# A change to a kernel

A Trainium2 kernel in raw Bass. Each change is traced through the code before it is run; then its result is given, and at the end why.

## The inputs

From the reference program:

~~~python
kernel_name = 'mk_flamingo_gated_d2_seqx_r8_1b9f37'
~~~

The reference program's inputs, by name, type and shape:

~~~text
x: float32 [16, 128, 256]
ctx_1024: float32 [16, 128, 128]
mask_BxS2_bf1: bool [16, 128]
g_xattn: float32 [2]
g_ffn: float32 [2]
L0_xattn_Wq: float32 [256, 2048]
L0_xattn_Wk: float32 [128, 2048]
L0_xattn_Wv: float32 [128, 2048]
L0_xattn_Wo: float32 [2048, 256]
L0_xattn_gq: float32 [128]
L0_xattn_gk: float32 [128]
L0_ffn_gate_W_packed: int32 [2048, 128]
L0_ffn_gate_scales: float32 [2048, 8]
L0_ffn_up_W_packed: int32 [2048, 128]
L0_ffn_up_scales: float32 [2048, 8]
L0_ffn_down_W_packed: int32 [256, 1024]
L0_ffn_down_scales: float32 [256, 64]
L1_xattn_Wq: float32 [256, 2048]
L1_xattn_Wk: float32 [128, 1024]
L1_xattn_Wv: float32 [128, 1024]
L1_xattn_Wo: float32 [2048, 256]
L1_ffn_W_router: float32 [8, 256]
L1_ffn_W_sgate: float32 [1, 256]
L1_ffn_Ws_gate_up: float32 [256, 1408]
L1_ffn_Ws_down: float32 [704, 256]
L1_ffn_We_gate_up: float32 [8, 256, 352]
L1_ffn_We_down: float32 [8, 176, 256]
~~~

## The kernel

This version passes the check below. Parts that the changes do not touch are left out, as marked.

~~~python
from contextlib import ExitStack
import concourse.bass as bass
from concourse import mybir
F32 = mybir.dt.float32
F32R = mybir.dt.float32r
I32 = mybir.dt.int32
U8 = mybir.dt.uint8
F8 = mybir.dt.float8e3
ALU = mybir.AluOpType
ACT = mybir.ActivationFunctionType
AX = mybir.AxisListType
P = 128
B = 16
D = 256
KD = D // P
H = 16
GB = 4
G = B // GB
N = GB * P
QH = 4
NQ = H // QH
EPS = 1e-5
MASKED = -float(2 ** 100)
SKV = 8
# ... lines 25 to 28 left out
def f32(ap):
    return ap.bitcast(F32)
class Core:
    def __init__(self, nc, ctx):
        self.nc, self.ctx = nc, ctx
        self.x = self.sb("x_sb", [P, B, D])
        self.ident = self.sb("ident", [P, P])
        self.gates = self.sb("gates", [P, 4])
        self.half = self.sb("half", [P, 16])
        self.bn, self.mv, self.rstd = self.sb("bn", [P, GB, 6]), self.sb("mv", [P, 7, GB]), self.sb("rstd", [P, GB])
        self.bank = [ctx.enter_context(nc.psum_tensor(f"bank{i}", [P, N], F32)) for i in range(8)]
        self.sems = []
        self.x_loaded = self.sem("x_loaded_first"), self.sem("x_loaded_rest")
    def sem(self, name):
        self.sems.append(self.nc.alloc_semaphore(name))
        return self.sems[-1]
# ... lines 45 to 48 left out
    def sb(self, name, shape, dt=F32):
        return self.ctx.enter_context(self.nc.sbuf_tensor(name, shape, dt))
# ... lines 51 to 58 left out
class TokenNorm:
    def __init__(self, nc, core, name, tiles=None):
        self.nc, self.core = nc, core
        self.bn, self.mv, self.rstd = tiles or (core.bn, core.mv, core.rstd)
        self.stats_ready, self.halves_ready, self.moments_ready, self.rstd_ready = self.sems = [
            core.sem(f"{n}_{name}") for n in ("stats_ready", "halves_ready", "moments_ready", "rstd_ready")]
    def statistics(self, dve, m):
        for b in range(GB):
            self.batch_statistics(m, b)
        self.moments(dve, m)
# ... lines 69 to 83 left out
    def root(self, pool, m):
        pool.wait_ge(self.moments_ready, m + 1)
        self.nc.gpsimd.tensor_tensor(self.rstd[:, :], self.mv[:, 1, :], self.core.half[:, 0:GB], ALU.pow).then_inc(self.rstd_ready, 1)
# ... lines 87 to 92 left out
        last = self.nc.vector.tensor_scalar(xn[:, b, :], flat(self.core.x[:, bass.ds(m * GB + b, 1), :]), self.mv[:, 0, b:b + 1],
                                            self.rstd[:, b:b + 1], ALU.subtract, ALU.mult)
# ... lines 95 to 98 left out
def flat(ap):
    return ap.rearrange("p a b -> p (a b)")
class EarlyWeights:
    def __init__(self, nc, core, offset, a):
        def at(name, shape, first):
            return nc.alloc_sbuf_tensor_at(name, shape, F32, offset=offset + 4 * first)
        self.v, self.k, self.o = at("v_early", [P, SKV * P], 0), at("k_early", [P, SKV * P], SKV * P), at("o_early", [P, H, D], 2 * SKV * P)
        self.ctx = at("ctx_early", [P, B, P], 2 * SKV * P + H * D)
        self.loaded = {n: core.sem(f"{n}_early_loaded") for n in "vkoc"}
        self.a = a
    def load(self, sp):
        a = self.a
        sp.dma_start(self.v[:, :], a["L1_xattn_Wv"]).then_inc(self.loaded["v"], 16)
# ... lines 112 to 222 stand in the diff
        Q0 C0 Rp1 T1 Q1 Kr2 S3 Qv0 Kr3 Sm2 Ch0 KN0 QT0 Cl0 Th1 Qv1 KH0 Qq0 W2 EX2 Sm3 QTc0 Tl1 Q2 R2 Qr0 EX3 C1
        Rp2 Qq1 QT1 Qv2 Q3 Ch1 R3 Qr1 T2 QTc1 Cl1 Qv3 Qq2 Qr2 KT0 Th2 KH1 Tl2 CT0 KTc0 W3 KH2 KT1 Rp3 QT2 C2 Qq3
        KH3 LNA0 KTc1 E0 QTc2 Ch2 E1 T3 KT2 Th3 KTc2 KT3 KTc3 Qp0 Qp1 Qp2 Cl2 QT3 Tl3 QTc3 LNB0 C3 Qr3 Ch3
        CT1 Cl3 Qp3 CN0 S4 Sm4"""
    only = {"LNA": 2, "LNB": 2, "X": 3, "CT": 2, "CN": NQ - 1, "E": NQ}
    order = []
    for word in text.split():
# ... lines 230 to 233 left out
def second_order():
    early = {(0, 0): "LA0", (0, 1): "LA1", (0, 2): "PL0", (0, 3): "E0 E1", (1, 0): "NA0", (1, 1): "NA1", (1, 2): "LB0", (1, 3): "LB1", (2, 0): "LB2",
# ... lines 236 to 240 left out
                 (1, 3): "NB2 NB3", (2, 0): "NX0 NX1", (2, 1): "RT0 RL0", (2, 2): "RS0", (2, 3): "RQ0"}
    final = """
        T0 Th0 Tl0 W0 EX1 S2 R1 Rp1 Sm2 C0 Ch0 Cl0 EA2 RQ1
# ... lines 244 to 249 stand in the diff
        if k + i // GB < G * NQ:
            order.extend((group, name, i % GB, j + 1) for name in names.split())
    def project(i, k):
        group, j = divmod(k - 1, NQ)
        if k < G * NQ:
            order.extend((group, name, i, j) for name in ("Q", "Qc"))
    def beside(words, g, routed):
        for word in words.split():
            name, i = word[:-1], int(word[-1])
            if name in ROUTE:
                if routed >= 0:
                    order.append((routed + 1, name, i, NQ - 1))
            elif name in NEXT:
                if g + 1 < G:
# ... lines 264 to 276 stand in the diff
    for k in range(G * NQ - 1):
        g, q = divmod(k, NQ)
        routed = g - 1 if q else g - 2
        for i in range(GB):
# ... lines 281 to 288 left out
            heads("Sm", i + 2, k)
            heads("C Ch Cl", i, k)
            beside(" ".join(w for w in behind.get((q, i), "").split() if w[:-1] != "SC"), g, routed)
# ... lines 292 to 297 stand in the diff
            order.append((G - 1, name, i, NQ - 1))
        elif name in ("SH", "XF", "WB", "E"):
            order.append((G - 1, name, i, NQ))
        else:
            heads(name, i, G * NQ - 1)
    return order
ROUTE = ("SR", "NA", "NM", "NB", "NX", "RT", "RL", "RS", "RQ", "RK", "PL", "SC")
# ... lines 305 to 310 stand in the diff
    def each(j, *names):
        return [(name, i, j) for i in range(4) for name in names]
    pre = NQ - 1
# ... lines 314 to 324 left out
    last = [s for j in range(1, NQ) for s in quad_order(j)
            if s[0] not in NEXT and not (j == NQ - 1 and s[0] in PROJ) and s[2] < NQ]
    last += [("LNF", 0, NQ)] + each(NQ, "W") + [("E", 0, NQ), ("E", 1, NQ)]
    return {"start": start, "first": first, "body": body, "last": last}
def with_weights(order, behind):
    out = []
    for name, i, j in order:
        out.append((name, i, j))
# ... lines 333 to 339 stand in the diff
        def sb(name, shape, dt=F32):
            return ctx.enter_context(nc.sbuf_tensor(f"{name}_a{L}", shape, dt))
        def pair(name, shape):
            return [sb(f"{name}_{p}", shape, F32R) for p in ("hi", "lo")]
        sems = {}
        def sem(name):
            if name not in sems:
                sems[name] = core.sem(f"{name}_a{L}")
            return sems[name]
# ... lines 349 to 354 left out
        ctx_raw = sb("ctx_raw", [P, GB, P])
# ... lines 356 to 360 left out
        if L == 0:
            q_tok = sb("q_tok", [P, 2, QH * P])
            q_sq = sb("q_sq", [P, 2, QH * P])
            k_raw = sb("k_raw", [P, GB, QH * P])
# ... lines 365 to 378 left out
        root = float(P) ** -0.5
        def out_of(b):
            return out_bank[b // 2][:, b % 2 * D:(b % 2 + 1) * D]
        def quads(g, j):
            return g * NQ + j
        def nth(per, m, i):
            return m * per + (i + 1)
        def round_of(name, g, j):
            if name in PROJ:
                return quads(g, j + 1)
            if name in NEXT:
                return g + 1
            if name in ROUTE:
# ... lines 392 to 398 stand in the diff
        filled = {n: sem(f"{n.lower()}_filled") for n in per if n not in ROUTE and n != "XF" and (L == 0 or n not in WEIGHTS)}
        released = {"X": sem("x_split"), "CT": sem("ct_split"), "K": sem("k_copied"), "KT": sem("kt_copied"),
                    "Q": sem("q_tok_copied" if L == 0 else "q_copied"), "QT": sem("q_copied")}
        if L == 0:
# ... lines 403 to 405 left out
            for part, order in orders.items():
                ring = [s for s in order if s[0] in RING]
                shift = len(ring) % 2 if part == "start" else 0
                rings[part] = ring, {s: (n + shift) % 2 for n, s in enumerate(ring)}
# ... lines 410 to 415 stand in the diff
        def walk(emit):
            if L == 0:
                for s in orders["start"]:
# ... lines 419 to 429 left out
        def bank_of(part, g, name, i, j):
# ... lines 431 to 433 left out
            return proj_bank[flat_ring.index((g, *fill)) % 2] if (g, *fill) in flat_ring else None
        @block.sync
        def _(sp):
# ... lines 437 to 442 stand in the diff
                    return slice(t * QH * P, (t + 1) * QH * P)
                def tokens(m):
                    own = slice(m * GB, (m + 1) * GB)
                    sp.dma_start(core.x[:, own, :], a["x"][own].rearrange("b s d -> s b d")).then_inc(core.x_loaded[m > 0], 16)
                def keys_of(t):
                    sp.dma_start(w["k_raw"][:, columns(t)], a["L0_xattn_Wk"][:, columns(t)]).then_inc(sem(f"wk_loaded{t}"), 16)
                def queries_of(t):
                    sp.dma_start(w["q_raw"][:, :, columns(t)], a["L0_xattn_Wq"].rearrange("(k p) n -> p k n", p=P)[:, :, columns(t)]).then_inc(sem(f"wq_loaded{t}"), 16)
# ... lines 451 to 457 left out
                sp.dma_start(w["v_raw"][:, :], a["L0_xattn_Wv"]).then_inc(sem("wv_loaded"), 16)
                sp.dma_start(w["o_raw"][:, :, :], a["L0_xattn_Wo"].rearrange("(h d) e -> d h e", d=P)).then_inc(sem("wo_loaded"), 16)
                for t in range(2, NQ):
                    keys_of(t)
                    queries_of(t)
                for m in range(1, G):
                    tokens(m)
# ... lines 465 to 470 stand in the diff
                sp.wait_ge(sem("cn_ready"), g)
                load(g)
            sp.wait_ge(filled["Q"], 4 * G * NQ)
# ... lines 474 to 478 left out
        def _(pe):
            def bank_free(part, g, step):
# ... lines 481 to 490 left out
                if at >= 2:
                    before, gb = ring, g
                elif part == "first":
                    before, gb = rings["start"][0], -1
                else:
                    before, gb = rings["body"][0], g - 1
# ... lines 497 to 499 left out
            def step(part, g, name, i, j):
# ... lines 501 to 503 left out
                if name in ROUTE:
                    router.tensor_step(pe, name, m, i, bank if name in RING else None)
                    return
# ... lines 507 to 512 stand in the diff
                    for b in range(GB):
                        last = nc.tensor.transpose(bank[:, b * P:(b + 1) * P], xn[:, b, i * P:(i + 1) * P], core.ident[:, :])
                elif name == "VT":
# ... lines 516 to 518 left out
                        last = nc.tensor.transpose(bank[:, a_ * P:(a_ + 1) * P], w["v_raw"][:, (4 * i + a_) * P:(4 * i + a_ + 1) * P], core.ident[:, :])
# ... lines 520 to 524 left out
                        last = nc.tensor.matmul(bank[:, h % 2 * D:(h % 2 + 1) * D], w["v_t"][:, h, :], w["o_raw"][:, h, :], start=True, stop=True)
# ... lines 526 to 532 left out
                elif name == "K":
                    if i % 2 == 0:
                        pe.wait_ge(sem("ct_split"), nth(2, g + (j + 1) // NQ, i // 2))
# ... lines 536 to 539 left out
                    last = three_pass(nc, bank[:, :], [c[:, i, :] for c in ct], [k[:, cols] for k in w["k"]], True, True)
                elif name == "Q":
                    if i == 0:
# ... lines 543 to 548 stand in the diff
                        last = three_pass(nc, bank[:, :], [a[:, k, i * P:(i + 1) * P] for a in xt], [a[:, k, cols] for a in w["q"]],
                                          k == 0, k == KD - 1)
                    for k in range(KD if L == 1 else 0):
# ... lines 552 to 557 left out
                elif name == "QT":
                    pe.wait_ge(sem("q_tok_copied"), nth(4, m, i))
                    for h in range(QH):
                        last = nc.tensor.transpose(bank[:, h * P:(h + 1) * P], q_tok[:, i % 2, h * P:(h + 1) * P], core.ident[:, :])
                elif name == "S":
                    if i == 0:
# ... lines 564 to 569 stand in the diff
                        keys = w["ctx_t"][:, bass.ds(batch * P, P)]
                    for h in range(QH):
                        last = nc.tensor.matmul(bank[:, h * P:(h + 1) * P], q[:, j % 2, h, i * P:(i + 1) * P],
# ... lines 573 to 611 left out
                last.then_inc(filled[name], 1)
# ... lines 613 to 615 left out
        def _(act):
            def step(part, g, name, i, j):
                m = round_of(name, g, j)
                fill = DRAINED.get(name, name)
# ... lines 620 to 625 stand in the diff
                    act.wait_ge(sem("s_filled"), 4 * G * NQ)
                    gate_up.weights_hi(act, i)
                if name in ("X", "CT", "KTc", "Qc", "QTc", "VTc", "VOc"):
                    act.wait_ge(filled[fill], nth(per[fill], m, i))
                if name == "X":
                    nc.scalar.activation(xt[0][:, i, :], bank[:, :], ACT.Copy).then_inc(sem("x_hi_ready"), 1)
                elif name == "CT":
                    nc.scalar.activation(flat(ct[0][:, 2 * i:2 * i + 2, :]), bank[:, 0:2 * P], ACT.Copy).then_inc(sem("ct_hi_ready"), 1)
                elif name == "WK":
                    act.wait_ge(sem(f"wk_loaded{i}"), 16)
                    cols = slice(i * QH * P, (i + 1) * QH * P)
                    nc.scalar.activation(w["k"][0][:, cols], w["k_raw"][:, cols], ACT.Copy).then_inc(sem("wk_hi"), 1)
                elif name == "WQ":
                    act.wait_ge(sem(f"wq_loaded{i}"), 16)
                    cols = slice(i * QH * P, (i + 1) * QH * P)
                    nc.scalar.activation(w["q"][0][:, :, cols], w["q_raw"][:, :, cols], ACT.Copy).then_inc(sem("wq_hi"), 1)
                elif name == "VTc":
                    nc.scalar.activation(flat(w["v_t"][:, 4 * i:4 * i + 4, :]), bank[:, :], ACT.Copy).then_inc(sem("vt_copied"), 1)
                elif name == "VOc":
                    nc.scalar.activation(flat(w["vo"][0][:, 2 * i:2 * i + 2, :]), bank[:, :], ACT.Copy).then_inc(sem("vo_hi"), 1)
# ... lines 646 to 664 left out
                elif name in ("EX", "EA"):
                    act.wait_ge(sem("bias_ready"), nth(4, m, i))
                    for h in range(QH) if L == 0 else range(1) if name == "EA" else range(1, QH):
                        scale = q_r[:, j % 2, i, h:h + 1] if L == 0 else root
                        last = nc.scalar.activation(probs[:, i % 2, h, :], s_bank[i % 2][:, h * P:(h + 1) * P] if L == 0 else scores[:, i % 2, h, :], ACT.Exp,
                                                    bias=nbias[:, i % 2, h:h + 1], scale=scale, accum_out=den[:, i % 2, h:h + 1])
                    if name == "EX":
                        last.then_inc(sem("exp_done"), 1)
                elif name == "Th":
                    act.wait_ge(sem("t_filled"), nth(4, m, i))
                    nc.scalar.activation(pt[0][:, :], t_bank[:, :], ACT.Copy).then_inc(sem("pt_hi_ready"), 1)
                elif name == "Ch":
                    act.wait_ge(sem("c_filled"), nth(4, m, i))
                    nc.scalar.activation(flat(pc[0][:, j % 2, i, :, :]), c_bank[:, :], ACT.Copy).then_inc(sem("pc_hi_ready"), 1)
                elif name == "CN":
# ... lines 680 to 685 left out
                    nc.scalar.activation(flat(cn[0][:, :, :]), flat(src[:, :, :]), ACT.Copy).then_inc(sem("cn_hi_ready"), 1)
# ... lines 687 to 689 left out
        def _(dve):
            def step(part, g, name, i, j):
                m = round_of(name, g, j)
                fill = DRAINED.get(name, name)
# ... lines 694 to 699 stand in the diff
                    gate_up.weights_lo(dve, i)
                elif name == "LNF":
                    norm_after.statistics(dve, 0)
                elif name == "LNA":
                    if L == 0:
                        dve.wait_ge(core.x_loaded[part != "start"], 16 if part == "start" else 16 * (G - 1))
                    norm.statistics(dve, m)
                elif name == "LNB":
                    norm.normalise(dve, m, xn, sem("xn_ready"))
# ... lines 709 to 712 left out
                elif name == "LB":
                    norm.normalise_batch(dve, m, i, xn, sem("xn_ready"))
                elif name == "X":
                    dve.wait_ge(sem("x_hi_ready"), nth(2, m, i))
                    nc.vector.tensor_tensor(xt[1][:, i, :], bank[:, :], f32(xt[0][:, i, :]), ALU.subtract).then_inc(sem("x_split"), 1)
                elif name == "CT":
                    dve.wait_ge(sem("ct_hi_ready"), nth(2, m, i))
                    hi, lo = (flat(c[:, 2 * i:2 * i + 2, :]) for c in ct)
# ... lines 721 to 729 left out
                elif name == "VOc":
                    dve.wait_ge(sem("vo_hi"), i + 1)
                    hi, lo = (flat(v[:, 2 * i:2 * i + 2, :]) for v in w["vo"])
# ... lines 733 to 768 left out
                            last = nc.vector.tensor_tensor_reduce(scores[:, i % 2, h, :], s_bank[i % 2][:, h * P:(h + 1) * P], w["bias"][:, batch * P:(batch + 1) * P],
                                                                  1.0, -3.0e38, ALU.add, ALU.max, nmax[:, i % 2, h:h + 1])
# ... lines 771 to 785 left out
                elif name == "Cl":
                    dve.wait_ge(sem("pc_hi_ready"), nth(4, m, i))
                    hi, lo = (flat(c[:, j % 2, i, :, :]) for c in pc)
                    nc.vector.tensor_tensor(lo, c_bank[:, :], f32(hi), ALU.subtract).then_inc(sem("pc_ready"), 1)
                elif name == "CM":
                    dve.wait_ge(sem("ctx_loaded"), m * 16 + 16)
                    mask = w["mask_col"][:, bass.ds(m * GB, GB)].unsqueeze(2).to_broadcast([P, GB, P])
                    nc.vector.tensor_tensor(cm[:, :, :], ctx_raw[:, :, :], mask, ALU.mult).then_inc(sem("ctx_masked"), 1)
                elif name == "CN":
                    dve.wait_ge(sem("cn_hi_ready"), m + 1)
                    src = ctx_raw if L == 0 else cm
                    nc.vector.tensor_tensor(flat(cn[1][:, :, :]), flat(src[:, :, :]), f32(flat(cn[0][:, :, :])),
                                            ALU.subtract).then_inc(sem("cn_ready"), 1)
                elif name == "E":
                    dve.wait_ge(sem("w_done"), g * H + (H if L == 0 or g < G - 1 else H - QH + 2 * i + 2))
# ... lines 801 to 803 left out
                    nc.vector.scalar_tensor_tensor(out=here, in0=out_bank[i][:, :], scalar=core.gates[:, L:L + 1], in1=here,
                                                   op0=ALU.mult, op1=ALU.add).then_inc(sem("out_read"), 1)
# ... lines 806 to 809 left out
        @block.gpsimd
        def _(pool):
# ... lines 812 to 817 stand in the diff
                elif name in ("LNA", "LM"):
                    norm.root(pool, m)
                elif name == "Rp":
                    pool.wait_ge(sem("rden_ready"), nth(4, m, i))
                    scale = rden[:, i % 2, :].unsqueeze(2).to_broadcast([P, QH, P])
                    nc.gpsimd.tensor_tensor(probs[:, i % 2, :, :], probs[:, i % 2, :, :], scale, ALU.mult).then_inc(sem("probs_scaled"), 1)
# ... lines 824 to 827 left out
                elif name == "KH":
# ... lines 829 to 831 left out
                    nc.gpsimd.tensor_tensor(keys, keys, scale, ALU.mult).then_inc(sem("kh_ready"), 1)
                elif name == "WK" and i >= 2:
                    pool.wait_ge(sem("wk_hi"), i + 1)
                    cols = slice(i * QH * P, (i + 1) * QH * P)
                    nc.gpsimd.tensor_tensor(w["k"][1][:, cols], w["k_raw"][:, cols], f32(w["k"][0][:, cols]), ALU.subtract).then_inc(sem("wk_split"), 1)
# ... lines 837 to 855 left out
def flamingo(nc, a, out):
    with ExitStack() as whole:
        core = Core(nc, whole)
        early, packed = None, None
        shared_space = (nc.sbuf_base + 31) // 32 * 32
        for layer in range(2):
            gate_up = None
            norm, router = TokenNorm(nc, core, f"a{layer}"), None
            if layer == 0:
                norm_ffn = TokenNorm(nc, core, "f0")
            else:
                whole.enter_context(nc.sbuf_tensor("router_space", [P, ROUTER_SPACE // 4], F32))
                router = Router(nc, core, a, shared_space)
            home = (nc.sbuf_base + 31) // 32 * 32
            with ExitStack() as ctx:
                def pair(name, shape):
                    return [ctx.enter_context(nc.sbuf_tensor(f"{name}_{p}{layer}", shape, F32R)) for p in ("hi", "lo")]
                def sb(name, shape, dt=F32):
                    return ctx.enter_context(nc.sbuf_tensor(f"{name}{layer}", shape, dt))
# ... lines 875 to 882 left out
                else:
                    w = {"vo": pair("wvo", [P, H, D])}
                    gate_up = SharedFront(nc, core, router)
                    w["q"], w["xt"] = pair("wq", [P, KD, H * P]), pair("xt_a", [P, KD, N])
                    w["ctx_t"] = sb("ctx_t", [P, B * P])
                    w["bias"] = sb("bias", [P, B * P])
# ... lines 889 to 902 stand in the diff
                early = EarlyWeights(nc, core, shared_space, a)
                feed_forward(nc, core, early, norm_ffn, packed)
                core.recycle_semaphores(list(early.loaded.values()))
class PackedWeights:
# ... lines 907 to 909 left out
    def __init__(self, nc, core, a, offset):
        self.nc, self.a = nc, a
        def at(name, shape, dt=F32):
            tile = nc.alloc_sbuf_tensor_at(f"{name}_dq", shape, dt, offset=self.end)
            self.end += 4 * int(shape[1] if len(shape) == 2 else shape[1] * shape[2] * shape[3])
            return tile
        self.end = offset
        self.words = at("words", [P, NF0 // P, 3, P], I32)
        self.scale_raw = at("scale_raw", [P, 3 * P])
        self.scale = at("scale", [P, NF0 // P, 3, 8])
        self.loaded = core.sem("packed_loaded")
    def load(self, sp):
        a = self.a
        def rows(v):
            return v.rearrange("(t p) c -> p t c", p=P)
        for m, name in enumerate(("gate", "up")):
            sp.dma_start(self.words[:, :, m, :], rows(a[f"L0_ffn_{name}_W_packed"])).then_inc(self.loaded, 16)
            sp.dma_start(self.scale_raw[:, m * P:(m + 1) * P].rearrange("p (t c) -> p t c", c=8), rows(a[f"L0_ffn_{name}_scales"])).then_inc(self.loaded, 16)
        for e in range(KD):
            sp.dma_start(self.words[:, :, 2, e * (P // 2):(e + 1) * (P // 2)],
                         a["L0_ffn_down_W_packed"][e * P:(e + 1) * P].rearrange("p (t c) -> p t c", c=P // 2)).then_inc(self.loaded, 16)
        sp.dma_start(self.scale_raw[:, 2 * P:3 * P].rearrange("p (e c) -> p e c", e=KD),
                     a["L0_ffn_down_scales"].rearrange("(e p) c -> p e c", p=P)).then_inc(self.loaded, 16)
    LOADS = 7
class SharedFront:
    def __init__(self, nc, core, router):
        self.nc, self.core, self.router = nc, core, router
        offset = (nc.sbuf_base + 31) // 32 * 32
        def at(name, shape, *kinds):
            tiles = [nc.alloc_sbuf_tensor_at(f"{name}_{view}", shape, dt, offset=self.end) for view, dt in kinds]
            self.end += 4 * shape[1] * shape[2]
            return tiles
        self.end = offset
        self.ws_raw, ws_lo = at("ws", [P, KD, 2 * I_SH], ("raw", F32), ("lo", F32R))
        self.we_raw, self.we_lo = at("we", [P, KD, 2 * E * I_MOE], ("raw", F32), ("lo", F32R))
        self.ws = at("ws", [P, KD, 2 * I_SH], ("hi", F32R)) + [ws_lo]
        self.xt_space = self.end
        self.xt = at("xt", [P, G, KD * N], ("hi", F32R)) + at("xt", [P, G, KD * N], ("lo", F32R))
        self.loaded, self.ws_hi, self.ws_split = core.sem("gate_up_loaded"), core.sem("ws_hi"), core.sem("ws_split")
        self.filled, self.x_hi_ready, self.released = core.sem("x_filled_f1"), core.sem("x_hi_ready_f1"), core.sem("x_released_f1")
    def load(self, dma, a):
        shared = a["L1_ffn_Ws_gate_up"].rearrange("(k c) n -> c k n", c=P)
        for half in range(2):
            dma.dma_start(self.ws_raw[:, :, half * FULL:(half + 1) * FULL], shared[:, :, half * I_SH:half * I_SH + FULL]).then_inc(self.loaded, 16)
            dma.dma_start(self.ws_raw[:, :, 2 * FULL + half * REST:2 * FULL + (half + 1) * REST],
                          shared[:, :, half * I_SH + FULL:(half + 1) * I_SH]).then_inc(self.loaded, 16)
        for k in range(KD):
            dma.dma_start(self.we_raw[:, k, :].rearrange("p (e n) -> p e n", e=E),
                          a["L1_ffn_We_gate_up"][:, k * P:(k + 1) * P, :].rearrange("e c n -> c e n")).then_inc(self.loaded, 16)
# ... lines 959 to 982 left out
def feed_forward(nc, core, early, norm, packed):
    NT = NF0 // P
    LAG = 2
    with ExitStack() as ctx:
        def sb(name, shape, dt=F32):
            return ctx.enter_context(nc.sbuf_tensor(f"{name}_f0", shape, dt))
        def pair(name, shape):
            return [sb(f"{name}_{p}", shape, F32R) for p in ("hi", "lo")]
        sems = {}
        def sem(name):
            if name not in sems:
                sems[name] = core.sem(f"{name}_f0")
            return sems[name]
# ... lines 996 to 1032 left out
        orders = {"start": start, "body": group_order(True, True), "last": group_order(True, False)}
        per = {"X": 2, "DG": NT, "DD": NT}
        filled = {n: sem(f"{n.lower()}_filled") for n in per}
        released = {n: sem(f"{n.lower()}_released") for n in filled}
        rings = {}
        for part, order in orders.items():
# ... lines 1039 to 1055 left out
        with nc.Block() as block:
            @block.sync
            def _(sp):
                sp.wait_ge(sem("value_ready"), 2 * NT)
                early.load(sp)
            @block.tensor
            def _(pe):
                def bank_free(part, g, step):
                    ring, slots = rings[part]
                    k = ring.index(step)
                    if k >= 2 or part != "start":
                        before, gb = (ring, g) if k >= 2 else (rings["body"][0], g - 1)
# ... lines 1068 to 1115 left out
            def _(act):
# ... lines 1117 to 1142 left out
            def _(dve):
# ... lines 1144 to 1147 left out
                def step(part, g, name, i, groups):
# ... lines 1149 to 1176 left out
                    elif name == "DG":
                        dve.wait_ge(sem("dg_hi_ready"), i + 1)
                        hi, lo = (v[:, :, :, i * P:(i + 1) * P] for v in gu)
# ... lines 1180 to 1223 left out
DUP = 64
# ... lines 1225 to 1231 left out
        self.nc, self.core, self.a, self.end = nc, core, a, offset
# ... lines 1233 to 1239 left out
        def sem(name):
            return core.sem(f"{name}_r")
        self.pay_space = offset
        self.pay = at("pay", [P, B, PAY])
        self.before, self.ones = at("before", [P, P], F32R), at("ones", [P, P], F32R)
# ... lines 1245 to 1257 left out
        self.norm = TokenNorm(nc, core, "f1", (at("bn", [P, GB, 6]), at("mv", [P, 7, GB]), at("rstd", [P, GB])))
# ... lines 1259 to 1263 left out
        self.loaded, self.normed = sem("loaded"), sem("normed")
        self.filled = {n: sem(f"{n.lower()}_filled") for n in ("SR", "NX", "RT", "RK")}
        self.released = {n: sem(f"{n.lower()}_released") for n in ("SR", "NX", "RT", "RK")}
# ... lines 1267 to 1271 left out
    def load(self, sp):
        sp.dma_start(self.raw[0:1, :], self.a["L1_ffn_W_sgate"]).then_inc(self.loaded, 16)
        sp.dma_start(self.raw[1:NF, :], self.a["L1_ffn_W_router"]).then_inc(self.loaded, 16)
# ... lines 1275 to 1311 left out
    def scalar_step(self, act, name, m, i, bank):
        nc = self.nc
        if name == "SR":
            act.wait_ge(self.filled["SR"], 1)
            nc.scalar.activation(flat(self.weights[:, :, :]), bank[:, 0:KD * NF], ACT.Copy).then_inc(self.released["SR"], 1)
        elif name == "NX":
            act.wait_ge(self.filled["NX"], 2 * m + i + 1)
            if m and i == 0:
                act.wait_ge(self.filled["RT"], m)
            nc.scalar.activation(self.tokens[:, i, :], bank[:, :], ACT.Copy).then_inc(self.released["NX"], 1)
        elif name == "RL":
            act.wait_ge(self.shifted_ready, m + 1)
            nc.scalar.activation(flat(self.expd[:, :, :]), flat(self.shifted[:, :, :]), ACT.Exp).then_inc(self.exp_ready, 1)
# ... lines 1325 to 1392 left out
        nc, before, tri, base = self.nc, self.before, self.tri, self.base
# ... lines 1394 to 1421 left out
    def sem(name):
        if name not in sems:
            sems[name] = core.sem(f"{name}_f1")
        return sems[name]
# ... lines 1426 to 1509 left out
    order = steps("NA 3 0", "NA 3 1", "NA 3 2", "NA 3 3", "NM 3")
# ... lines 1511 to 1523 left out
    filled = {"X": gate_up.filled, "XT": sem("xt_filled"), **router.filled}
# ... lines 1525 to 1872 left out
    def _(pool):
        for step in order:
            name, arg = step[0], step[1:]
            if name in ROUTE:
                router.gpsimd_step(pool, *routing(step))
            elif name == "DN":
                j, = arg
                pool.wait_ge(sem("dest_ready"), j + 1)
                pool.wait_ge(sem("y_ready"), j + 1)
                router.scatter(y_sb[:, j % 3, :], dest[:, j:j + 1], rows_out[:, :], sem(f"y_sent{j % 3}"))
# ... lines 1883 to 1903 left out
~~~

## The check

Each version is built for the chip and then run in the instruction-level simulator with its race detector on. The run must end, and the outputs must be finite and agree with the reference within bounds. A version can fail by a data race, a semaphore race, a deadlock, NaN or inf, wrong values, a read of memory that it has not written, or a refusal by the build. The simulator fills memory that was never written with NaN and refuses most reads of bytes that still belong to an earlier tile. The race detector takes semaphore waits and drains, with what follows from them, as order. Queue order serves between TensorE's matmuls and transposes, except in the row-tile case below; on another engine it does not order a compute instruction's write after an earlier compute instruction's read, whatever the distance. It also counts as data races, when nothing orders them, two engines on one PSUM bank and 32-partition quadrant, reads included; two matmuls from different row tiles of one tiling mode into one bank and quadrant; and two Pool instructions in which different Q7 cores both read or both write the same 16 partitions, the cores being counted from each operand's start partition. A wait on an engine's compute instruction covers its earlier compute instructions. Most reads of SBUF or PSUM bytes last written under another tensor's name are refused, padding included.

## Change 1, to the kernel above

~~~diff
--- before.py
+++ after.py
@@ -112,111 +112,102 @@
         sp.dma_start(self.k[:, :], a["L1_xattn_Wk"]).then_inc(self.loaded["k"], 16)
         sp.dma_start(self.ctx[:, :, :], a["ctx_1024"].rearrange("b s c -> s b c")).then_inc(self.loaded["c"], 16)
         sp.dma_start(self.o[:, :, :], a["L1_xattn_Wo"].rearrange("(h d) e -> d h e", d=P)).then_inc(self.loaded["o"], 16)
-def prepare_second(nc, core, Wq, w, a, early, norm):
-    kv, rep = SKV, H // SKV
-    nq_t, nk_t, nv_t = KD * H // 4, kv // 4, kv // 4
-    with ExitStack() as ctx:
+class SecondWeights:
+    PER = {"UV": SKV // 4, "UK": SKV // 4, "UC": G, "UQ": H // 2, "UO": H // 2, "UM": H // 2}
+    RELEASED = {"UO": "products_split", "UM": "products_split"}
+    def __init__(self, nc, core, a, w, early, ctx):
         def sb(name, shape, dt=F32):
             return ctx.enter_context(nc.sbuf_tensor(f"{name}_p1", shape, dt))
         def sem(name):
             return core.sem(f"{name}_p1")
-        q_raw = sb("q_raw", [P, KD, H * P])
-        k_raw, v_raw, o_raw, ctx_raw = early.k, early.v, early.o, early.ctx
-        v_t = sb("v_t", [P, kv, P])
-        loaded_q = [sem(f"loaded_q{k}") for k in range(KD)]
-        loaded_k, loaded_v, loaded_o = (early.loaded[n] for n in "kvo")
-        filled, hi_done, drained, split_done = (sem(n) for n in ("bank_filled", "hi_done", "transposes_drained", "split_done"))
-        q_t = sb("q_t", [P, H, KD, P])
-        k_t = sb("k_t", [P, kv, P])
-        maskrow, maskcol8 = sb("maskrow", [P, B * P], U8), sb("maskcol8", [P, B], U8)
-        loaded_c, loaded_m = early.loaded["c"], sem("loaded_m")
-        units = [("v_t", i) for i in range(nv_t)] + [("k_t", i) for i in range(nk_t)]
-        units += [("ctx", i) for i in range(G)] + [("vo", i) for i in range(H // 2)]
-        units += [("q_t", i) for i in range(nq_t)] + [("m", i) for i in range(KD * H // 4)]
-        def is_product(n):
-            return units[n][0] in ("vo", "m")
-        def before(n):
-            return sum(is_product(k) == is_product(n) for k in range(n))
-        with nc.Block() as block:
-            @block.sync
-            def _(sp):
-                for k in range(KD):
-                    sp.dma_start(q_raw[:, k, :], Wq[k * P:(k + 1) * P]).then_inc(loaded_q[k], 16)
-                sp.dma_start(maskrow[:, :], a["mask_BxS2_bf1"].rearrange("b s -> (b s)").partition_broadcast(P)).then_inc(loaded_m, 16)
-                with nc.allow_non_contiguous_dma("2 KB of mask, transposed"):
-                    sp.dma_start(maskcol8[:, :], a["mask_BxS2_bf1"].rearrange("b s -> s b")).then_inc(loaded_m, 16)
-            @block.gpsimd
-            def _(pool):
-                norm.root(pool, 0)
-            @block.tensor
-            def _(pe):
-                for n, (kind, i) in enumerate(units):
-                    out = core.bank[n % 8]
-                    if n >= 8:
-                        pe.wait_ge(split_done if is_product(n - 8) else drained, before(n - 8) + 1)
-                    if kind == "v_t":
-                        pe.wait_ge(loaded_v, 16)
-                        for a in range(4):
-                            last = nc.tensor.transpose(out[:, a * P:(a + 1) * P], v_raw[:, (4 * i + a) * P:(4 * i + a + 1) * P], core.ident[:, :])
-                    elif kind == "q_t":
-                        for s in loaded_q:
-                            pe.wait_ge(s, 16)
-                        for a in range(4):
-                            h, k = divmod(4 * i + a, KD)
-                            last = nc.tensor.transpose(out[:, a * P:(a + 1) * P], q_raw[:, k, h * P:(h + 1) * P], core.ident[:, :])
-                    elif kind == "k_t":
-                        pe.wait_ge(loaded_k, 16)
-                        for a in range(4):
-                            last = nc.tensor.transpose(out[:, a * P:(a + 1) * P], k_raw[:, (4 * i + a) * P:(4 * i + a + 1) * P], core.ident[:, :])
-                    elif kind == "ctx":
-                        pe.wait_ge(loaded_c, 16)
-                        for a in range(4):
-                            last = nc.tensor.transpose(out[:, a * P:(a + 1) * P], ctx_raw[:, 4 * i + a, :], core.ident[:, :])
-                    elif kind == "vo":
-                        if i == 0:
-                            pe.wait_ge(loaded_o, 16)
-                            pe.wait_ge(drained, nv_t)
-                        for a in range(2):
-                            h = 2 * i + a
-                            last = nc.tensor.matmul(out[:, a * D:(a + 1) * D], v_t[:, h // rep, :], o_raw[:, h, :], start=True, stop=True)
-                    else:
-                        pe.wait_ge(drained, nv_t + nk_t + G + i + 1)
-                        for a in range(4):
-                            h, k = divmod(4 * i + a, KD)
-                            last = nc.tensor.matmul(out[:, a * P:(a + 1) * P], q_t[:, h, k, :], k_t[:, h // rep, :], start=True, stop=True)
-                    last.then_inc(filled, 1)
-            def target(kind, i, part):
-                if kind == "vo":
-                    return flat(w["vo"][part][:, 2 * i:2 * i + 2, :])
-                return w["q"][part].rearrange("p k (h c) -> p h k c", c=P)[:, 2 * i:2 * i + 2, :, :]
-            def bank_view(n, kind):
-                return core.bank[n % 8][:, :].rearrange("p (h k c) -> p h k c", h=2, k=KD) if kind == "m" else core.bank[n % 8][:, :]
-            @block.scalar
-            def _(act):
-                for n, (kind, i) in enumerate(units):
-                    act.wait_ge(filled, n + 1)
-                    if kind == "v_t":
-                        nc.scalar.activation(flat(v_t[:, 4 * i:4 * i + 4, :]), core.bank[n % 8][:, :], ACT.Copy).then_inc(drained, 1)
-                    elif kind == "q_t":
-                        nc.scalar.activation(q_t[:, 2 * i:2 * i + 2, :, :].rearrange("p h k c -> p (h k c)"), core.bank[n % 8][:, :], ACT.Copy).then_inc(drained, 1)
-                    elif kind == "ctx":
-                        nc.scalar.activation(w["ctx_t"][:, i * N:(i + 1) * N], core.bank[n % 8][:, :], ACT.Copy).then_inc(drained, 1)
-                    elif kind == "k_t":
-                        nc.scalar.activation(flat(k_t[:, 4 * i:4 * i + 4, :]), core.bank[n % 8][:, :], ACT.Copy).then_inc(drained, 1)
-                    else:
-                        nc.scalar.activation(target(kind, i, 0), bank_view(n, kind), ACT.Copy).then_inc(hi_done, 1)
-            @block.vector
-            def _(dve):
-                norm.statistics(dve, 0)
-                dve.wait_ge(loaded_m, 32)
-                nc.vector.tensor_scalar(w["bias"][:, :], maskrow[:, :], 1.0, -MASKED, ALU.subtract, ALU.mult)
-                nc.vector.tensor_copy(w["mask_col"][:, :], maskcol8[:, :])
-                for n, (kind, i) in enumerate(units):
-                    if not is_product(n):
-                        continue
-                    dve.wait_ge(hi_done, before(n) + 1)
-                    nc.vector.tensor_tensor(target(kind, i, 1), bank_view(n, kind), f32(target(kind, i, 0)),
-                                            ALU.subtract).then_inc(split_done, 1)
+        self.nc, self.core, self.a, self.w, self.early = nc, core, a, w, early
+        self.q_raw = sb("q_raw", [P, KD, H * P])
+        self.v_t = sb("v_t", [P, SKV, P])
+        self.q_t = sb("q_t", [P, H, KD, P])
+        self.k_t = sb("k_t", [P, SKV, P])
+        self.maskrow, self.maskcol8 = sb("maskrow", [P, B * P], U8), sb("maskcol8", [P, B], U8)
+        self.loaded_q, self.loaded_m = sem("loaded_q"), sem("loaded_m")
+        self.filled, self.products_hi, self.products_split, self.copied = (sem(n) for n in ("unit_filled", "products_hi", "products_split", "transposes_copied"))
+    def place(self, order):
+        self.units = [(name, i) for _, name, i, _ in order if name in self.PER]
+        self.count = {}
+        for unit in self.units:
+            kind = unit[0] in self.RELEASED
+            self.count[unit] = 1 + sum((u[0] in self.RELEASED) == kind for u in self.count)
+        self.products = sum(u[0] in self.RELEASED for u in self.units)
+    def bank(self, name, i):
+        banks = self.core.bank[0:2] + self.core.bank[4:8]
+        return banks[self.units.index((name, i)) % len(banks)]
+    def load(self, sp):
+        nc, a = self.nc, self.a
+        sp.dma_start(self.q_raw[:, :, :], a["L1_xattn_Wq"].rearrange("(k p) n -> p k n", p=P)).then_inc(self.loaded_q, 16)
+        sp.dma_start(self.maskrow[:, :], a["mask_BxS2_bf1"].rearrange("b s -> (b s)").partition_broadcast(P)).then_inc(self.loaded_m, 16)
+        with nc.allow_non_contiguous_dma("2 KB of mask, transposed"):
+            sp.dma_start(self.maskcol8[:, :], a["mask_BxS2_bf1"].rearrange("b s -> s b")).then_inc(self.loaded_m, 16)
+    def made(self, engine, unit):
+        engine.wait_ge(self.products_split if unit[0] in self.RELEASED else self.copied, self.count[unit])
+    def tensor_step(self, pe, name, i):
+        nc, core, out = self.nc, self.core, self.bank(name, i)
+        n = self.units.index((name, i))
+        if n >= 6:
+            self.made(pe, self.units[n - 6])
+        if name == "UO":
+            if i == 0:
+                pe.wait_ge(self.early.loaded["o"], 16)
+            if i % 4 == 0:
+                self.made(pe, ("UV", i // 4))
+            for h in (2 * i, 2 * i + 1):
+                last = nc.tensor.matmul(out[:, h % 2 * D:(h % 2 + 1) * D], self.v_t[:, h * SKV // H, :], self.early.o[:, h, :], start=True, stop=True)
+        elif name == "UM":
+            if i % 4 == 0:
+                self.made(pe, ("UK", i // 4))
+            self.made(pe, ("UQ", i))
+            for a in range(4):
+                h, k = divmod(4 * i + a, KD)
+                last = nc.tensor.matmul(out[:, a * P:(a + 1) * P], self.q_t[:, h, k, :], self.k_t[:, h * SKV // H, :], start=True, stop=True)
+        else:
+            if i == 0:
+                pe.wait_ge(self.loaded_q if name == "UQ" else self.early.loaded[{"UV": "v", "UK": "k", "UC": "c"}[name]], 16)
+            for a in range(4):
+                n = 4 * i + a
+                if name == "UQ":
+                    source = self.q_raw[:, n % KD, n // KD * P:(n // KD + 1) * P]
+                elif name == "UC":
+                    source = self.early.ctx[:, n, :]
+                else:
+                    source = (self.early.v if name == "UV" else self.early.k)[:, n * P:(n + 1) * P]
+                last = nc.tensor.transpose(out[:, a * P:(a + 1) * P], source, core.ident[:, :])
+        last.then_inc(self.filled, 1)
+    def product(self, name, i, part, bank):
+        if name == "UO":
+            return flat(self.w["vo"][part][:, 2 * i:2 * i + 2, :]), bank[:, :]
+        return (self.w["q"][part].rearrange("p k (h c) -> p h k c", c=P)[:, 2 * i:2 * i + 2, :, :],
+                bank[:, :].rearrange("p (h k c) -> p h k c", h=2, k=KD))
+    def scalar_step(self, act, name, i):
+        nc, bank = self.nc, self.bank(name, i)
+        act.wait_ge(self.filled, self.units.index((name, i)) + 1)
+        if name in self.RELEASED:
+            target, source = self.product(name, i, 0, bank)
+            nc.scalar.activation(target, source, ACT.Copy).then_inc(self.products_hi, 1)
+            return
+        if name == "UQ":
+            target = self.q_t[:, 2 * i:2 * i + 2, :, :].rearrange("p h k c -> p (h k c)")
+        elif name == "UC":
+            target = self.w["ctx_t"][:, i * N:(i + 1) * N]
+        else:
+            target = flat((self.v_t if name == "UV" else self.k_t)[:, 4 * i:4 * i + 4, :])
+        nc.scalar.activation(target, bank[:, :], ACT.Copy).then_inc(self.copied, 1)
+    def vector_step(self, dve, name, i):
+        nc, w = self.nc, self.w
+        if name == "MB":
+            dve.wait_ge(self.loaded_m, 32)
+            nc.vector.tensor_scalar(w["bias"][:, :], self.maskrow[:, :], 1.0, -MASKED, ALU.subtract, ALU.mult)
+            nc.vector.tensor_copy(w["mask_col"][:, :], self.maskcol8[:, :])
+        elif name in self.RELEASED:
+            dve.wait_ge(self.products_hi, self.count[(name, i)])
+            bank = self.bank(name, i)
+            (hi, _), (lo, source) = (self.product(name, i, part, bank) for part in range(2))
+            nc.vector.tensor_tensor(lo, source, f32(hi), ALU.subtract).then_inc(self.products_split, 1)
 def quad_order(j):
     text = """
         K0 S1 Kc0 X0 EX0 Sm1 W0 R0 Kq0 K1 K2 W1 Rp0 K3 EX1 Kc1 Kq1 Kc2 Kr0 Kc3 X1 T0 R1 Th0 Kq2 S2 Kr1 Tl0 Kq3
@@ -244,6 +235,9 @@
         T1 Th1 Tl1 W1 EX2 S3 R2 Rp2 Sm3 SH0 C1 Ch1 Cl1 EA3 RK0
         T2 Th2 Tl2 PL0 W2 EX3 R3 Rp3 SH1 C2 Ch2 Cl2 SH2 XF0 WB0
         T3 Th3 Tl3 W3 SH3 WB1 C3 Ch3 Cl3 WB2 SH4 XF1 WB3 SH5 PL1 E0 E1"""
+    start = """
+        LNA0 UV0 UV1 UK0 UK1 UC0 UC1 LB0 LB1 LB2 LB3 UC2 X0 UC3 X1 UO0 UO1 UO2 UO3 UO4 UQ0 UO5 UQ1 UO6 UQ2 UO7 MB0 UQ3
+        UM0 UQ4 UM1 UQ5 UM2 UQ6 UM3 Q0 UQ7 UM4 UM5 Q1 UM6 Q2 UM7 Q3"""
     order = []
     def heads(names, i, k):
         group, j = divmod(k + i // GB - 1, NQ)
@@ -264,13 +258,16 @@
                     order.append((g, name, i, NQ - 1))
             elif g:
                 order.append((g - 1, name, i, NQ))
-    beside("LB0 LB1 LB2 LB3 X0 X1", -1, -1)
-    for i in range(GB):
-        project(i, 0)
+    for word in start.split():
+        if word[:-1] in PREPARE:
+            order.append((0, word[:-1], int(word[-1]), 0))
+        elif word[0] == "Q":
+            project(int(word[-1]), 0)
+        else:
+            beside(word, -1, -1)
     heads("S Sm EA EX", 0, 0)
     heads("S Sm EA", 1, 0)
     beside("CM0 CN0", -1, -1)
-    order.append((0, "SR", 0, NQ - 1))
     heads("R Rp", 0, 0)
     project(0, 1)
     project(1, 1)
@@ -292,6 +289,8 @@
             beside(" ".join(w for w in behind.get((q, i), "").split() if w[:-1] == "SC"), g, g - 2)
             heads("EA", i + 2, k)
             project(*((i + 2, k + 1) if i < 2 else (i - 2, k + 2)))
+            if (k, i) == (1, 0):
+                order.append((0, "SR", 0, NQ - 1))
     for word in final.split():
         name, i = word.rstrip("0123456789"), int(word[-1])
         if name in ROUTE:
@@ -305,6 +304,7 @@
 NEXT = ("LNA", "LNB", "LA", "LM", "LB", "X", "CT", "CM", "CN")
 PROJ = ("K", "Kc", "Kq", "Kr", "KN", "KH", "KT", "KTc", "Q", "Qc", "Qv", "Qq", "Qr", "Qp", "QT", "QTc")
 WEIGHTS = ("WK", "WQ", "VT", "VTc", "VO", "VOc")
+PREPARE = ("UV", "UK", "UC", "UO", "UQ", "UM", "MB")
 RING = ("X", "CT", "K", "Q", "KT", "QT", "SR", "NX", "RT", "RK", "XF", "VT", "VO")
 DRAINED = {"Kc": "K", "Qc": "Q", "Qv": "Q", "KTc": "KT", "QTc": "QT", "RL": "RT", "PL": "RK", "VTc": "VT", "VOc": "VO"}
 def orders_of():
@@ -333,7 +333,7 @@
         for word in behind.get(f"{name}{i}", "").split():
             out.append((word[:-1], int(word[-1]), 0))
     return out
-def attention(nc, core, block, layer, w, a, gate_up, norm, norm_after, packed, router):
+def attention(nc, core, block, layer, w, a, gate_up, norm, norm_after, packed, router, prep):
     L = layer
     ctx_dram = a["ctx_1024"]
     with ExitStack() as ctx:
@@ -392,7 +392,7 @@
                 return max(g - 1, 0)
             if name == "E":
                 return g
-            if name in WEIGHTS:
+            if name in WEIGHTS or name in PREPARE:
                 return 0
             return quads(g, j)
         per = {"X": 2, "CT": 2, "K": 4, "Q": 4, "KT": 4, "QT": 4, "NX": 2, "SR": 1, "RT": 1, "RK": 1, "XF": 2, "VT": 4, "VO": 8}
@@ -410,6 +410,7 @@
             assert all(len(rings[part][0]) % 2 == 0 and rings[part][0][-2:] == rings["body"][0][-2:] for part in ("first", "body"))
         else:
             flat_order = second_order()
+            prep.place(flat_order)
             flat_ring = [s for s in flat_order if s[1] in RING]
             released.update(router.released)
             released["XF"] = gate_up.released
@@ -437,6 +438,8 @@
             def load(g):
                 src = ctx_dram[bass.ds(g * GB, GB)].rearrange("b s c -> s b c")
                 sp.dma_start(ctx_raw[:, :, :], src).then_inc(sem("ctx_loaded"), 16)
+            if L == 1:
+                prep.load(sp)
             load(0)
             if L == 0:
                 def columns(t):
@@ -465,6 +468,7 @@
                 sp.dma_start(small[:, 0:2], a["g_xattn"].partition_broadcast(P)).then_inc(sem("small_loaded"), 16)
                 sp.dma_start(small[:, 2:4], a["g_ffn"].partition_broadcast(P)).then_inc(sem("small_loaded"), 16)
             if L == 1:
+                sp.wait_ge(prep.filled, len(prep.units))
                 router.load(sp)
                 router.blank_rows(sp)
             with sp.Fori(1, G) as g:
@@ -507,6 +511,10 @@
                 if name == "XF":
                     gate_up.transpose_tokens(0, i, bank)
                     return
+                if name in PREPARE:
+                    if name != "MB":
+                        prep.tensor_step(pe, name, i)
+                    return
                 if name == "X":
                     if i == 0:
                         pe.wait_ge(sem("xn_ready"), m + 1)
@@ -543,6 +551,8 @@
                         pe.wait_ge(sem("x_split"), nth(2, g + (j + 1) // NQ, 1))
                         if L == 0:
                             pe.wait_ge(sem("wq_split"), (j + 1) % NQ + 1)
+                    if L == 1 and m == 0 and i % 2 == 0:
+                        prep.made(pe, ("UM", i // 2))
                     h = (j + 1) % NQ * QH + i
                     cols = slice((j + 1) % NQ * QH * P, ((j + 1) % NQ + 1) * QH * P)
                     for k in range(KD if L == 0 else 0):
@@ -564,6 +574,8 @@
                         pe.wait_ge(sem("q_copied"), nth(4, quads(g, j), 3))
                         if L == 0:
                             pe.wait_ge(sem("kt_copied"), nth(4, quads(g, j), 3))
+                        elif quads(g, j) == 0:
+                            pe.wait_ge(prep.products_split, prep.products)
                     bank = s_bank[i % 2]
                     if L == 1:
                         batch = (g + j // NQ) * GB + i
@@ -620,6 +632,9 @@
                 bank = bank_of(part, g, name, i, j)
                 if name in ROUTE:
                     router.scalar_step(act, name, m, i, bank)
+                elif name in PREPARE:
+                    if name != "MB":
+                        prep.scalar_step(act, name, i)
                 elif name == "XF":
                     gate_up.tokens_hi(act, 0, i, bank)
                 elif name == "SH":
@@ -694,6 +709,8 @@
                 bank = bank_of(part, g, name, i, j)
                 if name in ROUTE:
                     router.vector_step(dve, name, m, i, bank)
+                elif name in PREPARE:
+                    prep.vector_step(dve, name, i)
                 elif name == "XF":
                     gate_up.tokens_lo(dve, 0, i, bank)
                 elif name == "SH":
@@ -812,6 +829,8 @@
             def step(part, g, name, i, j):
                 m = round_of(name, g, j)
                 if name in ROUTE:
+                    if name == "SR":
+                        pool.wait_ge(prep.filled, len(prep.units))
                     router.gpsimd_step(pool, name, m, i, None)
                 elif name == "LNF":
                     norm_after.root(pool, 0)
@@ -889,14 +908,14 @@
                     w["mask_col"] = sb("mask_col", [P, B])
                 if layer == 0:
                     packed = PackedWeights(nc, core, a, shared_space)
-                if layer == 1:
-                    prepare_second(nc, core, a["L1_xattn_Wq"], w, a, early, norm)
                 if layer == 0:
                     with nc.Block() as block:
-                        attention(nc, core, block, layer, w, a, gate_up, norm, norm_ffn, packed, router)
+                        attention(nc, core, block, layer, w, a, gate_up, norm, norm_ffn, packed, router, None)
                 else:
                     block = ctx.enter_context(nc.Block())
-                    attended = attention(nc, core, block, layer, w, a, gate_up, norm, norm_ffn, packed, router)
+                    with ExitStack() as dead:
+                        prep = SecondWeights(nc, core, a, w, early, dead)
+                    attended = attention(nc, core, block, layer, w, a, gate_up, norm, norm_ffn, packed, router, prep)
                     routed_feed_forward(nc, core, block, a, out, gate_up, router, home, attended)
             if layer == 0:
                 core.recycle_semaphores(norm_ffn.sems + [packed.loaded])
~~~

### Trace

1. Inventory, in diff order.
- `prepare_second`, with its own Block, is replaced by `SecondWeights`. It has 32 units over six banks (`bank[0:2] + bank[4:8]`) and the semaphores `unit_filled`, `products_hi`, `products_split`, `transposes_copied`, `loaded_q`, `loaded_m`.
- `second_order` gets a `start` text, and `SR` moves behind (k, i) = (1, 0).
- `PREPARE` is added, `attention` gains `prep`, and `round_of` gives 0 for those names.
- SP gets `prep.load(sp)` before `load(0)`, and a `prep.filled` wait before `router.load`.
- PE, ACT and DVE get dispatches; Q and S get waits.
- Pool waits on `prep.filled` at SR.
- The construction site builds `prep` inside `with ExitStack() as dead`, which closes before `attention` allocates.

2. Removed waits. The old Block ordered all preparation before attention. Products relied on it in Q (`w["q"]`), W (`w["vo"]`), S (`ctx_t`), Sm (`bias`) and CM (`mask_col`). The replacements must cover each of these, plus the reuse of `early` and of the preparation tiles.

3. Order text. The units are UV 2, UK 2, UC 4, UO 8, UQ 8, UM 8 = 32, each once. `LNA0` goes through `beside` with g = -1, giving group -1, and `round_of` gives g+1 = 0. `Q0` reaches `project(0, 0)`, where divmod(-1, 4) = (-1, 3) and m = 4*(-1)+4 = 0. Both match the old rounds. DVE "LNA" at L = 1 runs `norm.statistics(dve, 0)` and Pool "LNA" runs `norm.root(pool, 0)`, which replaces both removed calls.

4. `place`. Copied counts are UV 1-2, UK 3-4, UC 5-8, UQ 9-16. Product counts are UO 1-8, UM 9-16. ACT increments in the same order, so each count names the right step. Every semaphore has one incrementing engine.

5. Banks by hand. n=0 UV0 uses bank 0, n=1 UV1 bank 1, n=2 UK0 bank 4, n=5 UC1 bank 7. n=6 UC2 returns to bank 0 and waits copied >= 1. A middle trip: n=8 is UO0 on bank 4, after UK0 is copied (3). The last, n=31, is UM7 on bank 1; it waits for n=25, a product, through `products_split`. That increment comes from DVE, which itself waited on `products_hi`, so both readers are done. ACT and DVE never share a bank at once: DVE waits for ACT's hi copy, and the refill waits for DVE. The list skips banks 2 and 3. The lines naming `proj_bank` are left out; two projection banks fit the two skipped ones.

6. Unit dependencies. UO i reads `v_t` block h*8//16 = i for h = 2i, 2i+1, and `made(UV, i//4)` at i = 0 and 4 covers it. UM i reads `q_t` heads 2i and 2i+1, exactly UQ i's output, and `k_t` block i. UM0 follows UQ3, and UM4 follows UQ7. The UQ source has k = n % 2, h = n // 2, which agrees with the p h k c copy. Each matmul is a complete group with start=True in its own columns; clearing has_written bits does not erase finished data. Values are as before.

7. Could Q read unfinished weights? Q0 waits `made(UM, 0)` = products_split 9 and Q2 waits 10; each unit holds two heads, so odd i is covered. Quad 1 needs UM2 and UM3, but its first Q comes after S0 in PE order, and S waits for all 16 products. The hi parts precede through `products_hi`. That is closed by `pe.wait_ge(prep.products_split, prep.products)`.

8. S also needs `ctx_t`. UM7 waited for copied 16, so UC is covered transitively. `bias` is used on DVE at Sm; MB0 is earlier on DVE, with more than one instruction between and a semaphore chain through products_split and S. S banks and the output, T and C banks are first touched after that same wait, hence after all readers of the six.

9. Deadlock? PE reaches X0 after UC2; X0 needs LB3, which needs LNA and the Pool root, neither depending on later PE work. UC2 needs only ACT's UV0 copy. Q0 sits before UQ7 in PE order and needs only UM0's split, which DVE meets earlier. MB0 needs only the two mask DMAs (32). SR needs `router.load`, which SP issues after filled 32; PE passes 32 units before S. No cycle appears.

10. `early` against router space. SP's and Pool's waits at 32 mean PE, the sole reader of `early`, has finished. DVE's router steps follow Sm of a later S, so they are ordered too. The SR move keeps it ahead of any routed group: at k = 1, `routed` is -1. `flat_ring` is recomputed from the new order. The early load semaphores are passed to `recycle_semaphores(list(early.loaded.values()))`, the form used to keep `packed.loaded`.

11. The `dead` stack. Its tiles take 16 KiB (`q_raw`) + 4 + 16 + 4 + 2 KiB + 16 bytes, about 42 KiB, and attention's tiles then start at the same base. Which attention tiles are written before the last unit? `ctx_raw` by `load(0)`, issued directly behind the `q_raw` DMA; `xn` by LB0-LB3; and the Q copies. The Trainium skill's DMA page says two DMAs are not ordered by their queue, so an overlap with `q_raw` would be a race. Tiles fed from S (`scores`, `probs`, `den`, `pt`, `pc`) are safe by step 7's wait. `pc` alone is 2 x 16 KiB, `pt` 4 KiB and `probs` 4 KiB: 40 KiB in total, nearly enough to cover the 42 KiB prefix if allocated first. The allocation lines around `ctx_raw` are left out, so the overlap can be neither shown nor excluded.

12. Operands. ACT and DVE read PSUM and write SBUF, with one PSUM input per DVE instruction; Pool touches no PSUM. Nothing here is illegal.

13. Weighing. Every printed dependency closes. The riskiest access is `load(0)` into `ctx_raw`, with the `xn` writes, over the released preparation tiles; only the unseen allocation order decides it. The careful waits on `prep.filled` and the skipped projection banks point to deliberate space reuse. The forecast is a pass, with a data race as the main alternative.

Verdict before the run: it passes the check (chance of passing: 62 in 100).

### Result

The version passed the check.

## Why change 1 passed

A near version failed with a data race:

~~~text
PsumBankConflict: PSUM bank conflict (core 0): PE WRITE(bank4) and the earlier DVE READ(bank4) both use PSUM bank 4, partitions 0-31, and nothing orders them: the earlier instruction is DVE instruction #1092 and engine PE is only synchronized with DVE instructions through #1091.
Prior Instruction I-11732 : DVE TensorTensor wait:S[products_hi_p1]>=12 out=[dt.float32r@wq_lo1_set+768:[[4096, 128], [128, 2], [2048, 2], [1, 128]]] in=[dt.float32@bank4_set:[[512, 128], [1, 512]], dt.float32@wq_hi1_set+768:[[4096, 128], [128, 2], [2048, 2], [1, 128]]] op=AluOpType.subtract  update:S[products_split_p1]++1
[cut]
~~~

From that version to this one:

~~~diff
--- before.py
+++ after.py
@@ -575,5 +575,5 @@
                         if L == 0:
                             pe.wait_ge(sem("kt_copied"), nth(4, quads(g, j), 3))
-                        elif quads(g, j) == 1:
+                        elif quads(g, j) == 0:
                             pe.wait_ge(prep.products_split, prep.products)
                     bank = s_bank[i % 2]
~~~

The easiest place to break is the hand-over of the preparation banks. The ring in `bank` uses `core.bank[0:2] + core.bank[4:8]`, and before `tensor_step` reuses one of them it waits for the unit six places earlier. Nothing in that ring orders the last products' drains before another step writes those banks.

The near run shows the gap. Product count 12 is UM3: `products_hi_p1` >= 12, and the lo output at +768 is head 6. UM3 is unit 26, and 26 % 6 = 2 selects bank 4. The last ring waits on a product are UM4's on UM1 (count 10) and UM6's on UM2 (count 11). UM5 and UM7 wait on UQ5 and UQ6 through `copied`. PE was therefore covered through #1091, likely UM2's subtract, and not #1092, UM3's. The PE writer is not named; it is likely an attention step on bank 4, in or after the first quad's S.

With `quads(g, j) == 1` the first quad had no such wait. Here `elif quads(g, j) == 0:` makes the first S0 wait for `products_split` 16, so all DVE reads end first, and ACT's before them. The message states the rule of one bank and partitions 0-31 with nothing ordering them; the PSUM skill page has it by bank and quadrant.

The trace in hindsight. The forecast was right. Steps 7 and 8 decided it: all 16 products are awaited at the first S0, before the S, T, C and output banks are touched.

Step 5 is false where it says UM7 "waits for n=25, a product, through `products_split`". Unit 25 is UQ6, so the wait is `copied` >= 15; the last product the ring covers is UM2, count 11. That error hid why the S wait is indispensable.

Step 9 is false where Q0 "needs only UM0's split". It also waits for `x_split`, fed by X0 and X1, which stand earlier.

Step 11 is false where it puts `load(0)` "directly behind the `q_raw` DMA". `prep.load(sp)` issues the two mask DMAs between them; this changes nothing in the argument, since queue position orders none of these transfers.

Steps 5, 8 and 11 rested partly on left-out bank names or allocations. The pass settles step 11's doubt about `ctx_raw` and `xn` over the released tiles for the checker; it settles nothing about the chip.

To carry over. When a separate preparation block is merged into a stream that shares its PSUM banks, list the last unit on each bank and check that a wait covers its drain before the first new writer; a ring's own reuse waits stop short of its last units.
